# A change to a kernel

A Trainium2 kernel in Tile. Each change is traced through the code before it is run; then its result is given, and at the end why.

## The inputs

From the reference program:

~~~python
kernel_name = 'mk_adj_resnorm_d4_adj_256_1f9602'
~~~

The reference program's inputs, by name, type and shape:

~~~text
x: float32 [4096, 256]
adj: float32 [4096, 4096]
L0_gnn_W: float32 [512, 256]
L0_gnn_b: float32 [256]
L1_gnn_W1: float32 [64, 256]
L1_gnn_W2: float32 [64, 64]
L1_gnn_W3: float32 [64, 256]
L1_gnn_U1: float32 [2, 256, 256]
L1_gnn_U2: float32 [2, 256, 256]
L1_gnn_ln_g: float32 [256]
L1_gnn_ln_b: float32 [256]
L2_gnn_weight: float32 [513, 256]
L2_gnn_bias: float32 [256]
L3_gnn_W: float32 [256, 256]
L3_gnn_b: float32 [256]
~~~

## The kernel

This version passes the check below. Lines that stand in the diff are not repeated here, as marked.

~~~python
import math
from contextlib import ExitStack
import numpy as np
import concourse.bass as bass
import concourse.tile as tile
from concourse import mybir
from concourse.masks import make_identity
from concourse._compat import with_exitstack
F32 = mybir.dt.float32
I32 = mybir.dt.int32
F32R = mybir.dt.float32r
AF = mybir.ActivationFunctionType
ALU = mybir.AluOpType
AX = mybir.AxisListType
PSUM = bass.MemoryType.PSUM
DRAM = bass.MemoryType.DRAM
P = 128
D = 256
DA = 64
STEPS = 2
TOP_P = 0.9
LN_EPS = 1e-5
UPPER = -4096
BITS_HI = 0x3F800001
# ... lines 25 to 30 stand in the diff
def gnn_stack(ctx, tc, x, adjt, adjn, w0, b0, w1t, w2t, w3t, u1t, u2t, ln_g, ln_b, w2, b2, w3, b3, out):
    nc = tc.nc
    N = x.shape[0]
    NT = N // P
    LC = min(512, N)
    NLC = N // LC
    JP = min(8, NT)
    NJP = NT // JP
    J0 = min(4, NT)
    BITS_LO = int(np.array(0.09 / N, np.float32).view(np.int32))
    const = ctx.enter_context(tc.tile_pool(name="const", bufs=1))
    xpool = ctx.enter_context(tc.tile_pool(name="xpool", bufs=2))
    work = ctx.enter_context(tc.tile_pool(name="work", bufs=2))
    dram = ctx.enter_context(tc.tile_pool(name="dram", bufs=1, space=DRAM))
    ps_acc = ctx.enter_context(tc.tile_pool(name="ps_acc", bufs=2, space=PSUM))
    ps_tr = ctx.enter_context(tc.tile_pool(name="ps_tr", bufs=2, space=PSUM))
    ps_mm = ctx.enter_context(tc.tile_pool(name="ps_mm", bufs=2, space=PSUM))
    ps_lg = ctx.enter_context(tc.tile_pool(name="ps_lg", bufs=2, space=PSUM))
    keys = ExitStack()
    kT = keys.enter_context(tc.tile_pool(name="keys", bufs=1)).tile([P, N], F32, name="kT")
    ident = const.tile([P, P], F32, name="ident")
    make_identity(nc, ident)
    ones_row = const.tile([1, P], F32, name="ones_row")
    nc.vector.memset(ones_row, 1.0)
    ones_col = const.tile([P, 1], F32, name="ones_col")
    nc.vector.memset(ones_col, 1.0)
    mhalf = const.tile([P, 1], F32, name="mhalf")
    nc.vector.memset(mhalf, -0.5)
    deg1 = const.tile([P, NT], F32, name="deg1")
    rs = const.tile([P, NT], F32, name="rs")
# ... lines 61 to 69 stand in the diff
    def all_rows(t):
        return t.rearrange("(t p) d -> p t d", p=P)
    def load_w(pool, src, name):
        t = pool.tile([P, src.shape[0] // P, src.shape[1]], F32, name=name)
        nc.scalar.dma_start(t, src.rearrange("(c p) o -> p c o", p=P))
        return t
    def load_row(pool, src, name):
        t = pool.tile([1, src.shape[0]], F32, name=name)
        nc.scalar.dma_start(t, src[None, :])
        return t
    def load_bcast(pool, src, name):
        t = pool.tile([P, src.shape[0]], F32, name=name)
        nc.scalar.dma_start(t, src[None, :].to_broadcast([P, src.shape[0]]))
        return t
    def adj_piece(pool, src, it, c, tag, jp=JP, dt=F32):
        t = pool.tile([P, jp, P], dt, tag=tag, name=f"{tag}_{it}_{c}", bufs=4)
        (nc.gpsimd if dt is F32R else nc.sync).dma_start(t, src[it, :, c * jp : (c + 1) * jp, :])
        return t
    def split(pool, dst, src, tag="up"):
        up = pool.tile(list(src.shape), I32, tag=tag, name=tag, bufs=2)
        nc.vector.tensor_scalar(up, src.bitcast(I32), UPPER, None, op0=ALU.bitwise_and)
        nc.scalar.copy(dst[:, :, :D], up.bitcast(F32))
        nc.vector.tensor_sub(dst[:, :, D:], src, up.bitcast(F32))
    def adj_matmul(pool, acc, it, halves, jp, each=None):
        for c in range(NT // jp):
            a = adj_piece(pool, adjt, it, c, "adjt", jp, F32R)
            for j in range(jp):
                jt = c * jp + j
                nc.tensor.matmul(acc, a[:, j, :], halves(jt), start=(jt == 0), stop=(jt == NT - 1))
            if each is not None:
                each(c, a)
    def transposed(*srcs):
        n = 2 * len(srcs)
        ps = ps_tr.tile([P, 4, P], F32, tag="tr", name="tr")
        for s, src in enumerate(srcs):
            for c in range(2):
                nc.tensor.transpose(ps[:, 2 * s + c, :], src[:, c * P : (c + 1) * P], ident)
        t = work.tile([P, 4, P], F32, tag="xt", name="xt")
        nc.scalar.copy(t[:, :n, :], ps[:, :n, :])
        return t
    def ln_stats(t):
        st = work.tile([P, 6], F32, tag="bn6", name="bn6")
        nc.vector.bn_stats(st, t)
        mv = work.tile([P, 2], F32, tag="bn2", name="bn2")
        nc.vector.bn_aggr(mv, st)
        ve = work.tile([P, 1], F32, tag="ve", name="ve")
        nc.vector.tensor_scalar(ve, mv[:, 1:2], LN_EPS, None, op0=ALU.add)
        r = work.tile([P, 1], F32, tag="rstd", name="rstd")
        nc.gpsimd.tensor_tensor(r, ve, mhalf, op=ALU.pow)
        return mv, r
    def ln_apply(dst, t, stats):
        mv, r = stats
        nc.vector.tensor_scalar(dst, t, mv[:, 0:1], r, op0=ALU.subtract, op1=ALU.mult)
    def make_kT(n, it, xt):
        ps = ps_mm.tile([P, D], F32, tag="mm", name="k_ps")
        for c in range(2):
            nc.tensor.matmul(ps[:DA, :P], w3t_sb[:, c, :], xt[:, c, :], start=(c == 0), stop=(c == 1))
        nc.scalar.copy(kT[DA * n : DA * (n + 1), it * P : (it + 1) * P], ps[:DA, :P])
    with tc.tile_pool(name="l0", bufs=1) as l0, tc.tile_pool(name="l0w", bufs=2) as l0w:
        x0 = xpool.tile([P, NT, D], F32, tag="X", name="x0")
        x0h = l0.tile([P, NT, 2 * D], F32R, name="x0h")
        xr = all_rows(x)
        for c in range(NJP):
            s = slice(c * JP, (c + 1) * JP)
            nc.scalar.dma_start(x0[:, s, :], xr[:, s, :])
            for h in range(2):
                s = slice(c * JP + h * JP // 2, c * JP + (h + 1) * JP // 2)
                split(l0, x0h[:, s, :], x0[:, s, :])
        ones_r = l0.tile([P, 2], F32R, name="ones_r")
        nc.vector.tensor_copy(ones_r, ones_col.to_broadcast([P, 2]))
        w0_sb = load_w(l0, w0, "w0_sb")
        b0_sb = load_row(l0, b0, "b0_sb")
        w1t_sb = load_w(const, w1t, "w1t_sb")
        w3t_sb = load_w(const, w3t, "w3t_sb")
        w2t_sb = const.tile([DA, DA], F32, name="w2t_sb")
        nc.scalar.dma_start(w2t_sb, w2t)
        x1 = xpool.tile([P, NT, D], F32, tag="X", name="x1")
        def l0_main(it):
            acc = ps_acc.tile([P, 512], F32, tag="acc", name="acc")
            pn = ps_lg.tile([P, 512], F32, tag="lg", name="nef_ps")
            pd = ps_lg.tile([P, 512], F32, tag="lg", name="deg_ps")
            def products(c, a):
                b = adj_piece(l0w, adjn, it, c, "adjn", J0, F32R)
                for j in range(J0):
                    jt = c * J0 + j
                    nc.tensor.matmul(pn[:, :P], a[:, j, :], b[:, j, :], start=(jt == 0), stop=(jt == NT - 1))
                    nc.tensor.matmul(pd[:, :2], a[:, j, :], ones_r, start=(jt == 0), stop=(jt == NT - 1))
            adj_matmul(l0w, acc, it, lambda jt: x0h[:, jt, :], J0, products)
            junk = l0w.tile([P, P], F32, tag="diag", name="diag")
            nc.vector.scalar_tensor_tensor(junk, pn[:, :P], 1.0, ident, op0=ALU.mult, op1=ALU.mult,
                                           accum_out=nef[:, it : it + 1])
            deg = pd[:, 0:1]
            rd = work.tile([P, 1], F32, tag="rdeg", name="rdeg")
            nc.vector.tensor_scalar(rd, deg, 1.0, None, op0=ALU.max)
            nc.vector.reciprocal(rd, rd)
            d1 = deg1[:, it : it + 1]
            nc.vector.tensor_scalar(d1, deg, 1.0, None, op0=ALU.add)
            nc.vector.reciprocal(rs[:, it : it + 1], d1)
            nc.gpsimd.tensor_tensor(dinv[:, it : it + 1], d1, mhalf, op=ALU.pow)
            return acc, rd
        def l0_end(it, acc, rd):
            agg = work.tile([P, D], F32, tag="agg", name="agg")
            nc.scalar.activation(agg, acc[:, :D], AF.Copy, scale=rd)
            nc.vector.scalar_tensor_tensor(agg, acc[:, D:], rd, agg, op0=ALU.mult, op1=ALU.add)
            xi = x0[:, it, :]
            xt = transposed(xi, agg)
            ps = ps_mm.tile([P, D], F32, tag="mm", name="h_ps")
            for c in range(4):
                nc.tensor.matmul(ps, xt[:, c, :], w0_sb[:, c, :], start=(c == 0), stop=False)
            nc.tensor.matmul(ps, ones_row, b0_sb, start=False, stop=True)
            t = work.tile([P, D], F32, tag="t", name="t")
            nc.vector.scalar_tensor_tensor(t, ps, 0.0, xi, op0=ALU.max, op1=ALU.add)
            ln_apply(x1[:, it, :], t, ln_stats(t))
            nc.sync.dma_start(rows(x1_d, it), x1[:, it, :])
            make_kT(0, it, transposed(x1[:, it, :]))
        run = None
        for it in range(NT):
            new = l0_main(it)
            if run is not None:
                l0_end(it - 1, *run)
            run = new
        l0_end(NT - 1, *run)
    with tc.tile_pool(name="l1", bufs=1) as l1, tc.tile_pool(name="l1w", bufs=2) as l1w:
# ... lines 193 to 206 stand in the diff
            q1 = work.tile([DA, P], F32, tag="q1", name="q1")
            nc.scalar.copy(q1, ps[:DA, :P])
            ps = ps_mm.tile([P, D], F32, tag="mm", name="q_ps")
            nc.tensor.matmul(ps[:DA, :P], w2t_sb, q1, start=True, stop=True)
            qT = work.tile([P, P], F32, tag="qT", name="qT")
            nc.scalar.copy(qT[lo:hi, :], ps[:DA, :P])
            return qT[lo:hi, :]
        def logits_chunk(n, l, qT, c):
            s = slice(c * LC, (c + 1) * LC)
            pl = ps_lg.tile([P, 512], F32, tag="lg", name="lg")
# ... lines 217 to 223 stand in the diff
        ngr = N // GW
        def groups(src, dst):
# ... lines 226 to 249 stand in the diff
            nc.vector.memset(lo[:, 0:1], BITS_LO)
            nc.vector.tensor_copy(mass[id(lo)], st["z"])
            nc.vector.memset(hi[:, 0:1], BITS_HI)
            nc.vector.memset(mass[id(hi)], 0.0)
            for k in range(PROBES):
                if k == 0:
                    nc.vector.memset(pr[:, 0:1], (BITS_LO + BITS_HI) // 2)
                else:
                    a, b, c = small("pa"), small("pb"), small("pc")
                    nc.vector.tensor_sub(a, mass[id(hi)], thr)
                    nc.vector.tensor_sub(b, mass[id(lo)], mass[id(hi)])
                    nc.vector.tensor_sub(c, lo[:, 0:1], hi[:, 0:1])
                    nc.vector.reciprocal(b, b)
                    nc.vector.scalar_tensor_tensor(a, a, -AIM, b, op0=ALU.mult, op1=ALU.mult)
                    nc.vector.tensor_scalar(a, a, 0.05, None, op0=ALU.max)
                    nc.vector.scalar_tensor_tensor(a, a, 0.95, c, op0=ALU.min, op1=ALU.mult)
                    nc.vector.tensor_add(pr[:, 0:1], a, hi[:, 0:1])
                nc.vector.scalar_tensor_tensor(junk, e, pr[:, 0:1].bitcast(F32), e, op0=ALU.is_ge, op1=ALU.mult,
                                               accum_out=mass[id(pr)])
                f = small("pf", 1, I32)
                nc.vector.tensor_tensor(f, mass[id(pr)], thr, op=ALU.is_ge)
                nc.vector.copy_predicated(lo, f.to_broadcast([P, 2]), pr)
                f = small("pf", 1, I32)
                nc.vector.tensor_tensor(f, mass[id(pr)], thr, op=ALU.is_lt)
                nc.vector.copy_predicated(hi, f.to_broadcast([P, 2]), pr)
            st["base"] = mass[id(hi)]
            nc.vector.scalar_tensor_tensor(junk, e, hi[:, 0:1].bitcast(F32), e, op0=ALU.is_lt, op1=ALU.mult)
            st["cand"] = cand = small("cand", 8 * ngr)
            groups(junk, cand)
# ... lines 279 to 287 stand in the diff
                if r + 1 < rounds:
                    nc.vector.match_replace(cand, t8, cand, -3e38)
# ... lines 290 to 375 stand in the diff
            st["sc"] = sc = small("sc")
# ... lines 377 to 388 stand in the diff
                for j in range(G):
                    nc.tensor.transpose(ps[:, j, :], e[:, (g * G + j) * P : (g * G + j + 1) * P], ident)
                ats[g] = l1w.tile([P, 4, P], F32, tag="at", name="at")
                nc.scalar.copy(ats[g][:, :G, :], ps[:, :G, :])
            if st is not None:
# ... lines 394 to 408 stand in the diff
                                         stop=(jt == NT - 1))
                for f in ops.get(g, ()):
# ... lines 411 to 430 stand in the diff
            ps = ps_mm.tile([P, D], F32, tag="mm", name="z_ps")
            for c in range(4):
                u = cur["u1" if c < 2 else "u2"]
                nc.tensor.matmul(ps, xt[:, c, :], u[:, c % 2, :], start=(c == 0), stop=False)
            nc.tensor.matmul(ps, ident, res, start=False, stop=True)
            h = work.tile([P, D], F32, tag="h", name="h")
            nc.scalar.copy(h, ps)
            if n + 1 < STEPS:
# ... lines 439 to 504 stand in the diff
        for n in range(STEPS):
            if n:
                xa = xpool.tile([P, NT, D], F32, tag="X", name="xa")
                xr_d = all_rows(xa_d)
                for c in range(NJP):
                    s = slice(c * JP, (c + 1) * JP)
                    nc.sync.dma_start(xa[:, s, :], xr_d[:, s, :])
                cur["xf"], cur["xa"] = cur["xf_next"], xa
            if n + 1 < STEPS:
                cur["xf_next"] = xpool.tile([P, NT, D], F32, tag="X", name="xf_next")
            load_u(n)
            run_step(n)
    keys.close()
    with tc.tile_pool(name="l23", bufs=1) as l23:
        w2_sb = load_w(l23, w2[: 2 * D, :], "w2_sb")
        w2e_sb = load_bcast(l23, w2[2 * D, :], "w2e_sb")
        b2_sb = load_row(l23, b2, "b2_sb")
# ... lines 522 to 528 stand in the diff
            nc.sync.dma_start(x2c, x2r[:, s, :])
            split(l23, x2h[:, s, :], x2c)
        yh = [xpool.tile([P, NT // 2, 2 * D], F32R, tag="X", name=f"yh{k}") for k in range(2)]
        dinv2 = l23.tile([P, NT], F32, name="dinv2")
        nc.vector.tensor_mul(dinv2, dinv, dinv)
        def main(it, halves):
            acc = ps_acc.tile([P, 512], F32, tag="acc", name="acc")
            adj_matmul(l23, acc, it, halves, JP)
            return acc
        def l2_end(it, acc):
            nn = work.tile([P, D], F32, tag="agg", name="agg")
            nc.scalar.copy(nn, acc[:, :D])
            nc.vector.tensor_add(nn, nn, acc[:, D:])
            xi = work.tile([P, D], F32, tag="res", name="x2i")
            nc.sync.dma_start(xi, rows(x2_d, it))
            xt = transposed(xi, nn)
            ps = ps_mm.tile([P, D], F32, tag="mm", name="s_ps")
            for c in range(4):
                nc.tensor.matmul(ps, xt[:, c, :], w2_sb[:, c, :], start=(c == 0), stop=False)
            nc.tensor.matmul(ps, ones_row, b2_sb, start=False, stop=True)
            t = work.tile([P, D], F32, tag="t", name="t")
            nc.vector.scalar_tensor_tensor(t, w2e_sb, nef[:, it : it + 1], ps, op0=ALU.mult, op1=ALU.add)
            nc.vector.tensor_add(t, t, xi)
            x3 = work.tile([P, D], F32, tag="h", name="x3")
            ln_apply(x3, t, ln_stats(t))
            nc.sync.dma_start(rows(x3_d, it), x3)
            y = l23.tile([P, 1, D], F32, tag="y", name="y", bufs=2)
            nc.vector.tensor_scalar(y[:, 0, :], x3, dinv[:, it : it + 1], None, op0=ALU.mult)
            split(l23, yh[2 * it // NT][:, it % (NT // 2), None, :], y, "up1")
        def l3_end(it, acc):
            x3 = work.tile([P, D], F32, tag="res", name="x3i")
            nc.sync.dma_start(x3, rows(x3_d, it))
            a = work.tile([P, D], F32, tag="agg", name="agg")
            nc.scalar.activation(a, acc[:, :D], AF.Copy, scale=dinv[:, it : it + 1])
            nc.vector.scalar_tensor_tensor(a, acc[:, D:], dinv[:, it : it + 1], a, op0=ALU.mult, op1=ALU.add)
            nc.vector.scalar_tensor_tensor(a, x3, dinv2[:, it : it + 1], a, op0=ALU.mult, op1=ALU.add)
            xt = transposed(a)
            ps = ps_mm.tile([P, D], F32, tag="mm", name="o_ps")
            for c in range(2):
                nc.tensor.matmul(ps, xt[:, c, :], w3_sb[:, c, :], start=(c == 0), stop=False)
            nc.tensor.matmul(ps, ones_row, b3_sb, start=False, stop=True)
            t = work.tile([P, D], F32, tag="t", name="t")
            nc.vector.scalar_tensor_tensor(t, ps, 0.0, x3, op0=ALU.max, op1=ALU.add)
            o = work.tile([P, D], F32, tag="h", name="o")
            ln_apply(o, t, ln_stats(t))
            nc.sync.dma_start(rows(out, it), o)
        for halves, end in ((lambda jt: x2h[:, jt, :], l2_end), (lambda jt: yh[2 * jt // NT][:, jt % (NT // 2), :], l3_end)):
            acc = None
            for it in range(NT):
                new = main(it, halves)
                if acc is not None:
                    end(it - 1, acc)
                acc = new
            end(NT - 1, acc)
def kernel(x, adj, L0_gnn_W, L0_gnn_b, L1_gnn_W1, L1_gnn_W2, L1_gnn_W3, L1_gnn_U1, L1_gnn_U2,
# ... lines 584 to 590 stand in the diff
        "x": x,
        "adjt": blocks.transpose(0, 3, 2, 1),
        "adjn": blocks.transpose(2, 1, 0, 3),
        "w0": L0_gnn_W,
        "b0": L0_gnn_b,
        "w1t": np.asarray(L1_gnn_W1).T,
        "w2t": np.asarray(L1_gnn_W2).T,
        "w3t": np.asarray(L1_gnn_W3).T,
        "u1t": np.asarray(L1_gnn_U1).transpose(0, 2, 1),
        "u2t": np.asarray(L1_gnn_U2).transpose(0, 2, 1),
        "ln_g": L1_gnn_ln_g,
        "ln_b": L1_gnn_ln_b,
        "w2": L2_gnn_weight,
        "b2": L2_gnn_bias,
        "w3": L3_gnn_W,
        "b3": L3_gnn_b,
    }
    nc = bacc.Bacc("TRN2", target_bir_lowering=False, num_devices=1)
    arrays, args = {}, []
    for name, a in ins.items():
        a = np.ascontiguousarray(a)
        arrays[f"in_{name}"] = a
        args.append(nc.dram_tensor(f"in_{name}", a.shape, mybir.dt.from_np(a.dtype), kind="ExternalInput").ap())
    out = nc.dram_tensor("out", (n, D), F32, kind="ExternalOutput").ap()
# ... lines 615 to 618 stand in the diff
~~~

## The check

Each version is built for the chip and then run in the instruction-level simulator with its race detector on. The run must end, and the outputs must be finite and agree with the reference within bounds. A version can fail by a data race, a semaphore race, a deadlock, NaN or inf, wrong values, a read of memory that it has not written, or a refusal by the build. The simulator fills memory that was never written with NaN and refuses most reads of bytes that still belong to an earlier tile. Tile gives a tile its slot at its first write; tiles of one tag take their slots in the order in which the code first writes them, while other ready work may be reordered; a deadlock over slots is found when the kernel is built.

## Change 1, to the kernel above

~~~diff
--- before.py
+++ after.py
@@ -25,6 +25,8 @@
 ALL_BITS = 30
 NG = 16
 PROBES = 5
+LATER = 4
+PAD = 8
 AIM = 0.65
 TINY = 1e-18
 @with_exitstack
@@ -61,9 +63,11 @@
     dinv = const.tile([P, NT], F32, name="dinv")
     nef = const.tile([P, NT], F32, name="nef")
     x1_d = dram.tile([N, D], F32, name="x1_d")
-    x2_d = dram.tile([N, D], F32, name="x2_d")
+    x2_d = dram.tile([N + LATER * P, D], F32, name="x2_d")
     x3_d = dram.tile([N, D], F32, name="x3_d")
     xa_d = dram.tile([N, D], F32, name="xa_d")
+    xf_d = dram.tile([N, D], F32, name="xf_d")
+    list_d = dram.tile([(LATER + 1) * P, 1], I32, name="list_d")
     h_d = dram.tile([N, D], F32, name="h_d")
     def rows(t, it):
         return t[it * P : (it + 1) * P, :]
@@ -193,14 +197,30 @@
         g_sb = load_bcast(l1, ln_g, "g_sb")
         lb_sb = load_bcast(l1, ln_b, "lb_sb")
         cur = {}
+        ones_sq = l1.tile([P, P], F32, name="ones_sq")
+        nc.vector.memset(ones_sq, 1.0)
+        before = l1.tile([P, P], F32, name="before")
+        nc.gpsimd.affine_select(before, ones_sq, pattern=[[1, P]], compare_op=ALU.is_gt, fill=0.0, base=0,
+                                channel_multiplier=-1)
+        count8 = l1.tile([P, PAD], F32, name="count8")
+        nc.gpsimd.iota(count8, pattern=[[1, PAD]], base=0, channel_multiplier=0, allow_small_or_imprecise_dtypes=True)
+        ids = l1.tile([P, NT], I32, name="ids")
+        nc.gpsimd.iota(ids, pattern=[[P, NT]], base=0, channel_multiplier=1)
+        spare = l1.tile([P, 1], F32, name="spare")
+        nc.gpsimd.iota(spare, pattern=[[0, 1]], base=LATER * P, channel_multiplier=1, allow_small_or_imprecise_dtypes=True)
+        spare0 = l1.tile([P, 1], F32, name="spare0")
+        nc.vector.memset(spare0, 0.0)
+        blank = l1.tile([P, LATER], I32, name="blank")
+        nc.gpsimd.iota(blank, pattern=[[P, LATER]], base=N, channel_multiplier=1)
+        nc.sync.dma_start(list_d[: LATER * P, :].rearrange("(k p) o -> p (k o)", p=P), blank)
         def load_u(n):
             for name, src in (("u1", u1t), ("u2", u2t)):
                 t = l1.tile([P, 2, D], F32, tag=name, name=name)
                 nc.scalar.dma_start(t, src[n].rearrange("(c p) o -> p c o", p=P))
                 cur[name] = t
-        def query(n, i):
+        def query(n, xi):
             lo, hi = DA * n, DA * (n + 1)
-            xt = transposed(cur["xa"][:, i, :])
+            xt = transposed(xi)
             ps = ps_mm.tile([P, D], F32, tag="mm", name="q_ps")
             for c in range(2):
                 nc.tensor.matmul(ps[:DA, :P], w1t_sb[:, c, :], xt[:, c, :], start=(c == 0), stop=(c == 1))
@@ -217,7 +237,9 @@
             nc.tensor.matmul(pl[:, :LC], qT, kT[DA * n : DA * (n + 1), s], start=True, stop=True)
             nc.scalar.copy(l[:, s], pl[:, :LC])
         def new_logits():
-            return l1w.tile([P, N], F32, tag="l", name="l")
+            l = l1w.tile([P, N + PAD], F32, tag="e", name="e", bufs=3)
+            nc.vector.memset(l[:, N:], -1.0)
+            return l
         def small(tag, w=1, dt=F32):
             return work.tile([P, w], dt, tag=tag, name=tag)
         GW = max(N // NG, 8)
@@ -226,24 +248,24 @@
             for g in range(ngr):
                 nc.vector.max(dst[:, 8 * g : 8 * g + 8], src[:, g * GW : (g + 1) * GW])
         def exp_rows(st):
-            st["e"] = l1w.tile([P, N], F32, tag="e", name="e")
+            e = st["e"][:, :N]
             st["z"] = z = small("z")
-            nc.scalar.activation(st["e"], st["l"], AF.Exp, bias=st["m"], scale=1.0, accum_out=z)
+            nc.scalar.activation(e, e, AF.Exp, bias=st["m"], scale=1.0, accum_out=z)
             st["thr"] = small("thr")
             nc.vector.tensor_scalar(st["thr"], z, TOP_P, None, op0=ALU.mult)
         def peak_groups(st):
             st["cand"] = cand = small("cand", 8 * ngr)
-            groups(st["l"], cand)
+            groups(st["e"], cand)
             st["m"] = m = small("m")
             nc.vector.tensor_reduce(m, cand, axis=AX.X, op=ALU.max)
             nc.vector.tensor_scalar(m, m, -1.0, None, op0=ALU.mult)
             st["base"] = None
         def peak(st):
             st["m"] = m = small("m")
-            nc.vector.tensor_reduce(m, st["l"], axis=AX.X, op=ALU.max)
+            nc.vector.tensor_reduce(m, st["e"][:, :N], axis=AX.X, op=ALU.max)
             nc.vector.tensor_scalar(m, m, -1.0, None, op0=ALU.mult)
         def bracket(st):
-            e, thr = st["e"], st["thr"]
+            e, thr = st["e"][:, :N], st["thr"]
             lo, hi, pr = small("lo", 2, I32), small("hi", 2, I32), small("pr", 2, I32)
             mass = {id(t): t[:, 1:2].bitcast(F32) for t in (lo, hi, pr)}
             junk = l1.tile([P, N], F32, tag="s", name="junk")
@@ -279,9 +301,8 @@
         def pick(st, rounds):
             cand, thr, base = st["cand"], st["thr"], st["base"]
             W = 8 * rounds
-            g8 = small("g8")
-            nc.vector.tensor_reduce(g8, cand.rearrange("p (g k) -> p g k", k=8)[:, :, 7], axis=AX.X, op=ALU.max)
-            top = small("top", W)
+            top = small("top", W + 1)
+            nc.vector.tensor_reduce(top[:, W:], cand.rearrange("p (g k) -> p g k", k=8)[:, :, 7], axis=AX.X, op=ALU.max)
             for r in range(rounds):
                 t8 = top[:, 8 * r : 8 * r + 8]
                 nc.vector.max(t8, cand)
@@ -290,86 +311,95 @@
             cs = small("cs", W + 1)
             if base is None:
                 nc.vector.memset(cs[:, 0:1], 0.0)
-                te = small("te", W)
+                te = small("te", W + 1)
                 nc.scalar.activation(te, top, AF.Exp, bias=st["m"], scale=1.0)
             else:
                 nc.vector.tensor_copy(cs[:, 0:1], base)
                 te = top
             nc.vector.memset(cs[:, W:], 3e38)
             nc.vector.tensor_tensor_scan(cs[:, 1:W], te[:, : W - 1], te[:, : W - 1], cs[:, 0:1], op0=ALU.add, op1=ALU.max)
-            last, part = small("last", W), small("part", W)
-            nc.vector.tensor_scalar(part, cs[:, :W], thr, None, op0=ALU.is_lt)
-            nc.vector.scalar_tensor_tensor(last, cs[:, 1:], thr, part, op0=ALU.is_ge, op1=ALU.mult)
+            under, part = small("under", W), small("part", W)
+            count = small("count")
+            nc.vector.tensor_scalar(under, cs[:, :W], thr, 0.0, op0=ALU.is_lt, op1=ALU.add, accum_out=count)
+            nc.vector.scalar_tensor_tensor(part, cs[:, 1:], thr, under, op0=ALU.is_ge, op1=ALU.mult)
             st["t"] = t = small("t_thr")
-            nc.vector.scalar_tensor_tensor(part, last, 1.0, top, op0=ALU.mult, op1=ALU.mult, accum_out=t)
-            bad = small("bad")
-            nc.vector.tensor_tensor(bad, g8, top[:, W - 1 : W], op=ALU.max)
+            nc.vector.scalar_tensor_tensor(part, part, 1.0, te[:, :W], op0=ALU.mult, op1=ALU.mult, accum_out=t)
+            st["left"] = left = small("left")
+            nc.vector.tensor_scalar(part, te[:, :W], t, 0.0, op0=ALU.is_ge, op1=ALU.add, accum_out=left)
+            nc.vector.tensor_sub(left, left, count)
+            st["bad"] = bad = small("bad")
+            nc.vector.tensor_tensor(bad, te[:, W - 1 : W], te[:, W:], op=ALU.max)
             nc.vector.tensor_tensor(bad, bad, t, op=ALU.is_ge)
-            if base is None:
-                nxt = small("nxt")
-                nc.vector.scalar_tensor_tensor(part[:, 1:], last[:, : W - 1], 1.0, top[:, 1:], op0=ALU.mult, op1=ALU.mult,
-                                               accum_out=nxt)
-                nc.vector.tensor_tensor(nxt, nxt, t, op=ALU.is_ge)
-                nc.vector.scalar_tensor_tensor(bad, bad, float(P), nxt, op0=ALU.mult, op1=ALU.add)
+            nc.vector.scalar_tensor_tensor(bad, left, float(PAD), bad, op0=ALU.is_gt, op1=ALU.max)
+        def flag(st):
+            pb = ps_mm.tile([P, D], F32, tag="mm", name="bad_ps")
+            if st.get("later") is None:
+                nc.tensor.matmul(pb[:1, 0:1], st["bad"], ones_col, start=True, stop=True)
             else:
-                nc.vector.tensor_scalar(bad, bad, float(P), None, op0=ALU.mult)
-            def room():
-                te_thr, r = small("t_e"), small("room")
-                nc.vector.scalar_tensor_tensor(part, last, 1.0, te, op0=ALU.mult, op1=ALU.mult, accum_out=te_thr)
-                nc.vector.scalar_tensor_tensor(part, te, te_thr, te, op0=ALU.is_gt, op1=ALU.mult, accum_out=r)
-                nc.vector.tensor_add(r, r, cs[:, 0:1])
-                nc.vector.tensor_sub(r, thr, r)
-                tp = small("tp")
-                nc.vector.tensor_scalar(tp, te_thr, 1e-30, None, op0=ALU.max)
-                nc.vector.reciprocal(tp, tp)
-                nc.vector.tensor_mul(r, r, tp)
-                return te_thr, r
-            st["room"] = room
-            pb = ps_mm.tile([P, D], F32, tag="mm", name="bad_ps")
-            nc.tensor.matmul(pb[:1, :1], bad, ones_col, start=True, stop=True)
-            st["bad"] = pb
-        def tell_apart(s, e, t, room):
-            nc.vector.tensor_scalar(room, room, 1.0, TINY, op0=ALU.add, op1=ALU.mult)
-            nc.vector.tensor_scalar(s, e, t, -TINY, op0=ALU.is_equal, op1=ALU.mult)
-            nc.vector.tensor_tensor_scan(s, s, s, room, op0=ALU.add, op1=ALU.max)
+                nc.tensor.matmul(pb[:, 0:1], ones_sq, st["bad"], start=True, stop=True)
+                nc.tensor.matmul(pb[:, 1:2], before, st["bad"], start=True, stop=True)
+            st["bad_ps"] = pb
+        def bit_by_bit(st, s):
+            e, thr, t = st["e"][:, :N], st["thr"], st["t"]
+            h, fl, room = small("mass"), small("flip", 1, I32), small("room")
+            ti = t.bitcast(I32)
+            nc.vector.memset(ti, 1 << (ALL_BITS - 1))
+            for b in range(ALL_BITS - 1, -1, -1):
+                nc.vector.scalar_tensor_tensor(s, e, t, e, op0=ALU.is_ge, op1=ALU.mult, accum_out=h)
+                nc.vector.tensor_scalar(fl, h, thr, float(1 << b), op0=ALU.is_lt, op1=ALU.mult)
+                nc.vector.scalar_tensor_tensor(ti, fl, (1 << b) >> 1, ti, op0=ALU.bitwise_or, op1=ALU.bitwise_xor)
+            nc.vector.scalar_tensor_tensor(s, e, t, e, op0=ALU.is_gt, op1=ALU.mult, accum_out=h)
+            nc.vector.tensor_sub(room, h, thr)
+            nc.vector.reciprocal(h, t)
+            nc.vector.tensor_mul(room, room, h)
+            nc.vector.tensor_scalar(s, e, t, 0.0, op0=ALU.is_equal, op1=ALU.add, accum_out=h)
+            nc.vector.tensor_add(room, room, h)
+            nc.vector.tensor_scalar(room, room, -TINY, None, op0=ALU.mult)
+            nc.vector.tensor_scalar(s, s, TINY, None, op0=ALU.mult)
+            nc.vector.tensor_tensor_scan(s, s, ones_col.to_broadcast([P, N]), room, op0=ALU.add, op1=ALU.min)
             nc.vector.scalar_tensor_tensor(s, e, t, s, op0=ALU.subtract, op1=ALU.add)
+            nc.vector.scalar_tensor_tensor(e, s, 0.0, e, op0=ALU.is_gt, op1=ALU.mult)
+            nc.vector.memset(t, 1e-37)
+            nc.vector.memset(st["left"], 0.0)
         def settle(st):
-            e, thr = st["e"], st["thr"]
-            ties = st["base"] is not None
+            e, t, left = st["e"], st["t"], st["left"]
+            later = st.get("later")
+            pb = st["bad_ps"]
             nb = work.tile([1, 1], I32, tag="nbad", name="nbad")
-            nc.vector.tensor_copy(nb, st["bad"][:1, :1])
+            if later is None:
+                nc.vector.tensor_copy(nb, pb[:1, :1])
+            else:
+                sofar = small("sofar")
+                nc.vector.tensor_add(sofar, later["base"], pb[:, 0:1])
+                nc.vector.tensor_scalar(nb, sofar[:1, :1], float(LATER * P), None, op0=ALU.is_gt)
+                slot = small("slot")
+                nc.vector.tensor_add(slot, later["base"], pb[:, 1:2])
             v = nc.vector.value_load(nb[0:1, 0:1])
             s = l1.tile([P, N], F32, tag="s", name="s")
-            h, fl = small("mass"), small("flip", 1, I32)
-            def bit_by_bit(t, room):
-                ti = t.bitcast(I32)
-                nc.vector.memset(ti, 1 << (ALL_BITS - 1))
-                for b in range(ALL_BITS - 1, -1, -1):
-                    nc.vector.scalar_tensor_tensor(s, e, t, e, op0=ALU.is_ge, op1=ALU.mult, accum_out=h)
-                    nc.vector.tensor_scalar(fl, h, thr, float(1 << b), op0=ALU.is_lt, op1=ALU.mult)
-                    nc.vector.scalar_tensor_tensor(ti, fl, (1 << b) >> 1, ti, op0=ALU.bitwise_or, op1=ALU.bitwise_xor)
-                nc.vector.scalar_tensor_tensor(s, e, t, e, op0=ALU.is_gt, op1=ALU.mult, accum_out=h)
-                nc.vector.tensor_sub(room, thr, h)
-                nc.vector.reciprocal(h, t)
-                nc.vector.tensor_mul(room, room, h)
-            if ties:
-                t, room = st["room"]()
-                with tc.If(v > P - 1):
-                    bit_by_bit(t, room)
-                tell_apart(s, e, t, room)
-            else:
-                with tc.If(v > 0):
-                    t, room = st["room"]()
-                    with tc.If(v > P - 1):
-                        bit_by_bit(t, room)
-                    tell_apart(s, e, t, room)
-                    nc.vector.scalar_tensor_tensor(e, s, 0.0, e, op0=ALU.is_ge, op1=ALU.mult)
-                    nc.vector.memset(st["t"], -3e38)
+            with tc.If(v > 0):
+                bit_by_bit(st, s)
+                if later is not None:
+                    nc.vector.memset(st["bad"], 0.0)
+                    nc.vector.tensor_copy(sofar, later["base"])
+            if later is not None:
+                it = later["tile"]
+                at = small("at", 1, I32)
+                nc.vector.tensor_sub(slot, slot, spare)
+                nc.vector.scalar_tensor_tensor(at, slot, st["bad"], spare, op0=ALU.mult, op1=ALU.add)
+                later["base"] = sofar
+                nc.gpsimd.indirect_dma_start(
+                    out=list_d, out_offset=bass.IndirectOffsetOnAxis(ap=at[:, 0:1], axis=0),
+                    in_=ids[:, it : it + 1], in_offset=None)
+            go, no, eight = small("go", PAD), small("no", PAD), small("eight", PAD)
+            nc.vector.tensor_scalar(go, count8, left, None, op0=ALU.is_lt)
+            nc.vector.tensor_scalar(no, go, -1.0, None, op0=ALU.add)
+            nc.vector.scalar_tensor_tensor(eight, go, t, no, op0=ALU.mult, op1=ALU.add)
+            nc.vector.match_replace(e, eight, e, 0.0)
             kq = small("kq", NQ)
             for c in range(NQ):
                 q = slice(c * QW, (c + 1) * QW)
-                nc.vector.scalar_tensor_tensor(e[:, q], (s if ties else st["l"])[:, q], 0.0 if ties else st["t"], e[:, q],
-                                               op0=ALU.is_ge, op1=ALU.mult, accum_out=kq[:, c : c + 1])
+                nc.vector.scalar_tensor_tensor(e[:, q], e[:, q], t, e[:, q], op0=ALU.is_ge, op1=ALU.mult,
+                                               accum_out=kq[:, c : c + 1])
             kept = small("kept")
             nc.vector.tensor_reduce(kept, kq, axis=AX.X, op=ALU.add)
             nc.vector.tensor_scalar(kept, kept, 1e-12, None, op0=ALU.max)
@@ -377,12 +407,15 @@
             nc.vector.reciprocal(sc, kept)
         NQ = 4
         QW = N // NQ
-        def pieces(n, i, st, nxt, ops):
+        def pieces(n, st, nxt, ops):
             G = LC // P
+            i = None
             if st is not None:
+                i = st["tile"]
                 e = st["e"]
                 acc_a = ps_acc.tile([P, 512], F32, tag="acc", name="acc_a")
-                acc_r = ps_acc.tile([P, 512], F32, tag="acc", name="acc_r")
+                if i is not None:
+                    acc_r = ps_acc.tile([P, 512], F32, tag="acc", name="acc_r")
             ats, adjs = {}, {}
             def turn(g):
                 ps = ps_tr.tile([P, 4, P], F32, tag="tr", name="at_ps")
@@ -394,15 +427,16 @@
                 turn(0)
             for g in range(NLC):
                 if nxt is not None:
-                    logits_chunk(n, nxt["l"], nxt["q"], g)
+                    logits_chunk(n, nxt["e"], nxt["q"], g)
                 if st is not None:
                     if g + 1 < NLC:
                         turn(g + 1)
-                    adjs[g] = adj_piece(l1w, adjt, i, g, "adjq", G)
-                    for j in range(G):
-                        jt = g * G + j
-                        nc.tensor.matmul(acc_r[:, :D], adjs[g][:, j, :], cur["xf"][:, jt, :],
-                                         start=(jt == 0), stop=False)
+                    if i is not None:
+                        adjs[g] = adj_piece(l1w, adjt, i, g, "adjq", G)
+                        for j in range(G):
+                            jt = g * G + j
+                            nc.tensor.matmul(acc_r[:, :D], adjs[g][:, j, :], cur["xf"][:, jt, :],
+                                             start=(jt == 0), stop=False)
                     for j in range(G):
                         jt = g * G + j
                         nc.tensor.matmul(acc_a[:, :D], ats[g][:, j, :], cur["xa"][:, jt, :], start=(jt == 0),
@@ -411,20 +445,34 @@
                     f()
             if st is None:
                 return
-            nc.tensor.matmul(acc_r[:, :D], ident, cur["xf"][:, i, :], start=False, stop=True)
             xa_new = work.tile([P, D], F32, tag="xa_new", name="xa_new")
+            if i is not None:
+                nc.tensor.matmul(acc_r[:, :D], ident, cur["xf"][:, i, :], start=False, stop=True)
             nc.scalar.activation(xa_new, acc_a[:, :D], AF.Copy, scale=st["sc"])
-            if n + 1 < STEPS:
-                xf_new = cur["xf_next"][:, i, :]
-                nc.sync.dma_start(rows(xa_d, i), xa_new)
+            if i is None:
+                xf_new = gathered(xf_d, st, "xf_new")
             else:
-                xf_new = work.tile([P, D], F32, tag="xf_new", name="xf_new")
-            nc.scalar.activation(xf_new, acc_r[:, :D], AF.Copy, scale=rs[:, i : i + 1])
+                if n + 1 < STEPS:
+                    xf_new = cur["xf_next"][:, i, :]
+                    nc.sync.dma_start(rows(xa_d, i), xa_new)
+                else:
+                    xf_new = work.tile([P, D], F32, tag="xf_new", name="xf_new")
+                nc.scalar.activation(xf_new, acc_r[:, :D], AF.Copy, scale=rs[:, i : i + 1])
+                if n + 1 == STEPS:
+                    nc.sync.dma_start(rows(xf_d, i), xf_new)
             st["new"] = xf_new, xa_new
-        def mix(n, i, xf_new, xa_new):
+        def gathered(src, st, tag):
+            t = work.tile([P, D], F32, tag=tag, name=tag)
+            nc.gpsimd.indirect_dma_start(
+                out=t, out_offset=None, in_=src, in_offset=bass.IndirectOffsetOnAxis(ap=st["from"][:, 0:1], axis=0))
+            return t
+        def mix(n, st, xf_new, xa_new):
             xt = transposed(xf_new, xa_new)
+            i = st["tile"]
             if n == 0:
                 res = cur["xa"][:, i, :]
+            elif i is None:
+                res = gathered(h_d, st, "res")
             else:
                 res = work.tile([P, D], F32, tag="res", name="res")
                 nc.sync.dma_start(res, rows(h_d, i))
@@ -439,66 +487,83 @@
                 nc.sync.dma_start(rows(h_d, i), h)
                 make_kT(n + 1, i, xt[:, 2:4, :])
             return h
-        def after(n, i, st):
+        def after(n, st):
+            i = st["tile"]
             def s1():
-                st["h"] = mix(n, i, *st["new"])
+                st["h"] = mix(n, st, *st["new"])
                 if n + 1 == STEPS:
-                    st["x1"] = work.tile([P, D], F32, tag="x1r", name="x1r")
-                    nc.sync.dma_start(st["x1"], rows(x1_d, i))
+                    if i is None:
+                        st["x1"] = gathered(x1_d, st, "x1r")
+                    else:
+                        st["x1"] = work.tile([P, D], F32, tag="x1r", name="x1r")
+                        nc.sync.dma_start(st["x1"], rows(x1_d, i))
             def s2():
-                st["ln"] = ln_stats(st["h"])
-            def s3():
                 h = st["h"]
-                ln_apply(h, h, st["ln"])
+                ln_apply(h, h, ln_stats(h))
                 nc.vector.tensor_mul(h, h, g_sb)
                 nc.vector.tensor_add(h, h, lb_sb)
                 nc.vector.tensor_add(h, h, st["x1"])
-                st["ln"] = ln_stats(h)
-            def s4():
-                h = st["h"]
-                ln_apply(h, h, st["ln"])
-                nc.sync.dma_start(rows(x2_d, i), h)
-            def rest():
-                s2()
-                s3()
-                s4()
-            return [s1] if n + 1 < STEPS else [s1, rest]
+                ln_apply(h, h, ln_stats(h))
+                if i is None:
+                    nc.gpsimd.indirect_dma_start(
+                        out=x2_d, out_offset=bass.IndirectOffsetOnAxis(ap=st["to"][:, 0:1], axis=0), in_=h, in_offset=None)
+                else:
+                    nc.sync.dma_start(rows(x2_d, i), h)
+            return [s1] if n + 1 < STEPS else [s1, s2]
+        def put_off(k):
+            st = {"tile": None}
+            st["to"] = to = small("to", 1, I32)
+            nc.sync.dma_start(to, list_d[k * P : (k + 1) * P, :])
+            st["from"] = fr = small("from", 1, I32)
+            nc.vector.tensor_scalar(fr, to, float(N - 1), None, op0=ALU.min)
+            st["q"] = query(n, gathered(xa_d, st, "xg"))
+            st["e"] = new_logits()
+            return st
         def run_step(n):
+            last_step = n + 1 == STEPS
+            later = {"base": spare0} if last_step else None
             tiles = {}
             last = []
-            for i in range(-2, NT):
-                st = tiles.get(i)
+            end = NT + 1 + LATER if last_step else NT
+            for i in range(-2, end):
+                st = tiles.pop(i, None)
                 cd = tiles.get(i + 1)
                 nxt = None
                 if i + 2 < NT:
-                    nxt = tiles[i + 2] = {"q": query(n, i + 2), "l": new_logits()}
+                    nxt = {"tile": i + 2, "q": query(n, cur["xa"][:, i + 2, :]), "e": new_logits()}
+                    if last_step:
+                        nxt["later"] = later
+                elif NT < i + 2 < end:
+                    nxt = put_off(i + 2 - NT - 1)
+                if nxt is not None:
+                    tiles[i + 2] = nxt
                 ops = {}
                 def at(g, f, *args):
                     ops.setdefault(g, []).append(lambda: f(*args))
-                if last:
-                    at(1, last[0])
-                if n == 0:
-                    if cd is not None:
-                        peak_groups(cd)
-                        at(1, exp_rows, cd)
-                        at(3, pick, cd, 6)
-                        at(4, settle, cd)
-                    pieces(n, i, st, nxt, ops)
+                for g, f in zip((1, 2), last):
+                    at(g, f)
+                if cd is not None and cd["tile"] is not None:
+                    if later is not None:
+                        later["tile"] = cd["tile"]
+                    peak_groups(cd)
+                    at(1, exp_rows, cd)
+                    at(2, pick, cd, 8 if last_step else 6)
+                    at(4, flag, cd)
+                    at(5, settle, cd)
+                    pieces(n, st, nxt, ops)
                 else:
                     if cd is not None:
                         bracket(cd)
-                    if last:
-                        at(2, last[1])
-                    pieces(n, i, st, nxt, ops)
+                    pieces(n, st, nxt, ops)
                     if cd is not None:
                         pick(cd, 8)
-                    if nxt is not None:
-                        peak(nxt)
-                        exp_rows(nxt)
-                    if cd is not None:
-                        settle(cd)
-                last = after(n, i, st) if st is not None else []
-                tiles.pop(i, None)
+                        flag(cd)
+                if nxt is not None and nxt["tile"] is None:
+                    peak(nxt)
+                    exp_rows(nxt)
+                if cd is not None and cd["tile"] is None:
+                    settle(cd)
+                last = after(n, st) if st is not None else []
             for f in last:
                 f()
         cur["xa"] = cur["xf"] = x1
@@ -522,7 +587,7 @@
         w3_sb = load_w(l23, w3, "w3_sb")
         b3_sb = load_row(l23, b3, "b3_sb")
         x2h = l23.tile([P, NT, 2 * D], F32R, name="x2h")
-        x2r = all_rows(x2_d)
+        x2r = all_rows(x2_d[:N, :])
         for c in range(NT // J0):
             s = slice(c * J0, (c + 1) * J0)
             x2c = l23.tile([P, J0, D], F32, tag="x2c", name="x2c", bufs=2)
@@ -584,7 +649,8 @@
            L1_gnn_ln_g, L1_gnn_ln_b, L2_gnn_weight, L2_gnn_bias, L3_gnn_W, L3_gnn_b):
     import concourse.bacc as bacc
     from concourse.bass_utils import run_bass_kernel_spmd
-    adj = np.asarray(adj)
+    x = np.asarray(x)[::-1]
+    adj = np.asarray(adj)[::-1, ::-1]
     n = adj.shape[0]
     blocks = adj.reshape(n // P, P, n // P, P)
     ins = {
@@ -615,4 +681,4 @@
     with tile.TileContext(nc) as tc:
         gnn_stack(tc, *args, out)
     r = run_bass_kernel_spmd(nc, [arrays], core_ids=[0])
-    return r.results[0]["out"]
+    return r.results[0]["out"][::-1]
~~~

### Trace

1. The hunks, in the diff's order.
 - Constants `LATER = 4`, `PAD = 8`.
 - DRAM: `x2_d` grows by 512 rows; `xf_d` and `list_d` ([640, 1] I32) are new.
 - l1 constants: `ones_sq`, `before`, `count8`, `ids`, `spare`, `spare0`, `blank`, and a DMA of `blank` into `list_d`.
 - `query` takes a row tile instead of an index.
 - `new_logits` makes one tile of N+8 columns, tag "e", bufs=3; tag "l" goes away and exp runs in place.
 - `pick`: `top` and `te` are W+1 wide; `count`, `left`, `bad` are new.
 - `flag`: one or two matmuls into a ps_mm tile.
 - `bit_by_bit` and `settle` are rewritten; `match_replace` runs on `e`; an indirect DMA writes `list_d`.
 - `pieces`, `mix`, `after` take a path with `i is None` that gathers rows from DRAM.
 - `put_off` makes work tiles with tags "to", "from", "xg".
 - `run_step` runs to NT+1+LATER in the last step.
 - The host reverses rows and columns, and reverses the result.

2. Is "e" deep enough at bufs=3? Iteration i memsets the pad of tile i+2, while tile i is transposed and tile i+1 is in `settle`. Tile i-1 was last read by `turn` in iteration i-1. Three are live, so three slots suffice. The two removed "l" tiles pay for the third, so SBUF use does not grow there.

3. Is the pad sound? `nc.vector.memset(l[:, N:], -1.0)` fills 8 columns. In `settle`, `eight` holds t where `count8 < left` and `go*t + (go-1)` = -1 elsewhere. With left=3, three ties at t become 0 and five pad entries match -1. With left=0 all eight match the pad. No kept value can be -1, since exp is not negative.

4. Does t match e exactly? In the case `base is None`, `te` is Exp of `top` with the bias `st["m"]`, as `e` is, and the accumulation sums a single nonzero entry. `cs` does not decrease, so `part` has one hit. `te[:, W:]` is written, because `top[:, W:]` is written by the reduce before the activation. These values close.

5. Does `bit_by_bit` keep the right ties? With c ties, x = c - (thr-h)/t and room = -x*TINY. The scan gives TINY*(k-x) at tie k, so ties with k > x stay: the last ones in reversed order, the first ones in the original. That agrees with the host's reversal.

6. Is `flag` legal in PSUM? `pb[:, 0:1]` and `pb[:, 1:2]` both use start=True in one bank. The Trainium skill says that a first matmul clears bits and not data, and each of these is a group of one matmul, so the first column survives. `before` is 1 where m-p > 0, which makes an exclusive prefix.

7. Are the list indices in range? A flagged row goes to base + prefix. If `sofar` exceeds 512, the If zeroes `bad` and restores the base. Other rows go to 512+p, at most 639. `list_d` has 640 rows, and rows 0..511 are filled first from `blank` with N..N+511. `to` stays inside the N+512 rows of `x2_d`, and `from` is clamped to N-1. Indices in one scatter are unique, as the skill requires.

8. Do the ops still run? `at(5, settle, cd)` needs NLC of at least 6. The passing code already needed g=4, and NT divisible by JP=8, so N of 2560 is excluded and N is at least 3072. Closed.

9. The last-step loop by hand, past the regular tiles.
 - i = NT-2: cd = NT-1 settles, and the list is complete. i+2 = NT satisfies neither branch, so there is no nxt.
 - i = NT-1: nxt = put_off(0), stored as tiles[NT+1].
 - i = NT: nxt = put_off(1); cd is tile 0 of the list.
 - i = NT+1: nxt = put_off(2); st is list tile 0, popped here; cd is list tile 1.
 - i = NT+2: nxt = put_off(3); st is list tile 1; `last` belongs to list tile 0.
 The counts agree: k runs over 0..3.

10. How long do `to` and `from` live? `small` is `work.tile([P, w], dt, tag=tag, name=tag)` and `work` has bufs=2. For list tile 0, `nc.sync.dma_start(to, ...)` is issued at i = NT-1. Its last read is `IndirectOffsetOnAxis(ap=st["to"][:, 0:1], axis=0)` in `s2`. `last = after(n, st)` is set at the end of i = NT+1, so s1 and s2 run inside `pieces` of i = NT+2. `from` is read at i = NT+1 for `xf_new`, and again in s1 at NT+2 for `res` and `x1r`.

11. Slots of tag "to": to(0) takes the first, to(1) the second, at NT-1 and NT. At i = NT+1, put_off(2) writes to(2), which must take to(0)'s slot. That slot is free only after the scatter in s2 of NT+2, later in the code. Can the scheduler reorder its way out, bringing s2 of list tile 0 ahead of to(2)?

12. Follow what s2 of tile 0 needs. It needs h, from `mix`, which needs `st["new"]`: `xa_new` is the activation over `acc_a` of tile 0, finished in `pieces` at NT+1. `acc_a` needs `ats[g]`, copied from the `at_ps` tiles that `turn` writes, tag "tr" of ps_tr.
 In the code, iteration NT+1 calls `put_off(2)` first. It calls `query(n, gathered(xa_d, st, "xg"))`, whose `transposed(xi)` also makes a "tr" tile. That tile is first written before any `at_ps` of `pieces(n, st, nxt, ops)` in the same iteration, and tiles of one tag are first written in code order.
 The transpose needs `xg`; the gather needs from(2), which is computed from to(2); to(2) needs to(0)'s slot.
 The ring closes: to(2) waits for s2 of tile 0, s2 waits for `acc_a` of tile 0, that waits for `at_ps`, that comes behind the query's "tr" tile, and that waits for to(2). Tag "from" alone forms the same ring through s1.

13. Is the ring conditional? No. LATER = 4 is static, put_off runs whether or not a row is flagged, and nothing in it is inside an If. A third list tile is always traced while tile 0 still has readers.

14. Do the other carried tiles have the same fault? `thr`, `z`, `m` of a list tile are written in one iteration and last read by `settle` in the next, after the following tile's write: two live, two slots. `sc` is read one iteration after it is written. `sofar` and its base are two. `x1r` and `h` live within s1 and s2. `bad_ps` has no other "mm" tile between `flag` and `settle`. Only `to` and `from` outlive their slots.

15. Remaining places, briefly. `xf_d` and `h_d` have all N rows written before the gathers in code order, and Tile tracks those dependencies. The `blank` DMA has a last dimension with a step of 128 elements; the skill says that this lowers to one descriptor per element, which is slow and not wrong. Whether the builder objects to it is not shown.

16. Weighing: arithmetic, indices and PSUM use close. The slot ring over "to" and "from" against the order of "tr" holds on every schedule, and such a ring is found when the kernel is built, before any value is computed. The forecast is a deadlock; a builder refusal of some new operand is a lesser possibility.

Verdict before the run: it deadlocks (chance of passing: 5 in 100).

### Result

The version deadlocked.

~~~text
DeadlockException: Deadlock detected!
Tile to_32553 (needed by I-32554, InstDMACopy from kernel.py::516) is waiting for a slot of tag 'to' (without tag= or offset=, a tile's tag is its name) of pool 'work' (bufs=2); all of that tag's slots are held by to_31944, to_32184.
Tile e_32998 (needed by I-32999, InstMemset from kernel.py::241) is waiting for a slot of tag 'e' (without tag= or offset=, a tile's tag is its name) of pool 'l1w' (bufs=3); all of that tag's slots are held by e_31966, e_32206, e_32575.
If the tiles on a line above must be live at the same time, raise bufs= for their tag or give some of them another tag.
  line 681, in kernel: with tile.TileContext(nc) as tc:
~~~

## Trying a fix

Step 12 found it: to_32553 is to(2), with to_31944 and to_32184 as to(0) and to(1). e_32998, list tile 3's, merely queues behind the stall. Since to(3) and from(3) also precede tile 0's last readers in NT+2, both tags need four slots, not three.

~~~diff
--- before.py
+++ after.py
@@ -513,7 +513,7 @@
         def put_off(k):
             st = {"tile": None}
-            st["to"] = to = small("to", 1, I32)
+            st["to"] = to = work.tile([P, 1], I32, tag="to", name="to", bufs=LATER)
             nc.sync.dma_start(to, list_d[k * P : (k + 1) * P, :])
-            st["from"] = fr = small("from", 1, I32)
+            st["from"] = fr = work.tile([P, 1], I32, tag="from", name="from", bufs=LATER)
             nc.vector.tensor_scalar(fr, to, float(N - 1), None, op0=ALU.min)
             st["q"] = query(n, gathered(xa_d, st, "xg"))
~~~

With LATER slots, each of the four list tiles owns its index slots and no write under these tags waits for a reader. Then e(3) can take the slot of e(0), whose transposes lie in NT+1. Four more one-column slots cost very little SBUF. What remains open is a fault hidden behind the deadlock: a race or a refusal around the indirect DMAs, or wrong values in the list path. A pass is more likely than not. Chance of passing: 77 in 100.

The patched version passed the check.

The pass confirms that four slots for `to` and for `from` remove the deadlock, with no order added and nothing of the change given up. It does not show that both edits were needed. "both tags need four slots, not three" holds for `to`; for `from` the code does not show it, since the gathers that read it may be moved ahead. The patched version was not run on a chip.

## Why change 1 failed

The rule, from the message and the code: a tag has `bufs` slots, and a slot is free only after its tile's last access, write or read. A blocked first write becomes a deadlock when the last access of every tile that holds one of the tag's slots itself waits for it, for example through data or through a first-write order; here both take part, the order being that of "tr".

In the kernel before the change `small` also had two slots, but no tile carried an index from its query to its final store.

On a chip. The build stops while the instructions are being ordered, so no program exists and nothing reaches a chip.

The trace in hindsight. Step 12 decided it, on the iteration counts of steps 9 to 11; the recount gives the same trips.

Step 14 is false in "`thr`, `z`, `m` of a list tile are written in one iteration and last read by `settle`": `settle` reaches only `thr`, through `bit_by_bit`; a list tile's `z` is last read in `bracket`, and its `m` in `exp_rows` of the iteration that writes it. Two slots still suffice. Step 1 calls `bad` new in `pick`, but the code before the change already made it there.

Step 12's last sentence, that `from` alone forms the same ring, does not follow from the code. The gathers that read the first tile's `from` wait for no `acc_a`, so they may be moved ahead of the third tile; step 16 repeats the slip. A version with only `to` raised was not run, and the patched version raises both tags. The pass settles that three `e` slots suffice (step 2), and that the builder accepts the strided `blank` DMA left open in step 15.

To carry over. When a change adds a pipeline of deferred tiles, count for each carried tile how many later tiles of its tag are first written before its last reader. Where that reaches `bufs`, look for anything that keeps the reader from moving ahead of the blocked write: data that it needs, or a first-write order such as another tag's.
